# A change to a kernel

A Trainium2 kernel in raw Bass. Each change is traced through the code before it is run; then its result is given, and at the end why.

## The inputs

From the reference program:

~~~python
kernel_name = 'mk_conv_preact_d2_conv_nchw256_7aa2aa'
~~~

The reference program's inputs, by name, type and shape:

~~~text
x: float32 [8, 256, 128, 128]
L0_conv_w_embed: float32 [256, 256, 4, 4]
L0_conv_b_embed: float32 [256]
L0_conv_cpb_w1: float32 [512, 2]
L0_conv_cpb_b1: float32 [512]
L0_conv_cpb_w2: float32 [8, 512]
L0_conv_w_qkv: float32 [768, 256]
L0_conv_b_qkv: float32 [768]
L0_conv_w_proj: float32 [256, 256]
L0_conv_b_proj: float32 [256]
L0_conv_w_unembed: float32 [256, 256, 4, 4]
L0_conv_b_unembed: float32 [256]
L1_conv_w1: float32 [64, 256]
L1_conv_w2: float32 [256, 64]
~~~

## The kernel

This version passes the check below. Parts that the changes do not touch are left out, as marked.

~~~python
import concourse.bass as bass
from concourse import mybir
from contextlib import ExitStack
B, C, H, W = 8, 256, 128, 128
PT = 4
HP, WP_ = H // PT, W // PT
N = HP * WP_
NH_, HD = 8, 32
HID = C // 4
CPB = 512
REL = 2 * HP - 1
UB = (2 * HP - PT) * WP_
GN_EPS = 1e-5
def build(nc, a, plane_sums):
# ... lines 15 to 19 left out
    d_wu = nc.dram_tensor("split_unembed", [2, 4, 2, 128, 2, 2, 2, 128], f32, kind="Internal").ap()
    d_tab = nc.dram_tensor("bias_table", [2, NH_, REL * REL], f32, kind="Internal").ap()
# ... lines 22 to 26 left out
    with ctx:
        def region(*layouts):
            seen, most = {}, 0
            for layout in layouts:
                with ExitStack() as piece:
                    size = 0
                    for name, shape, dt in layout:
                        seen[name] = piece.enter_context(nc.sbuf_tensor(name, shape, dt))
                        k = 2 if dt == bf16 else 4
                        for s in shape[1:]:
                            k *= s
                        size += (k + 31) // 32 * 32
                    most = max(most, size)
            ctx.enter_context(nc.sbuf_tensor("hold_" + layouts[0][0][0], [128, most // 4], f32))
            return seen
        r = region(
# ... lines 43 to 46 left out
            [("raw", [128, 2, UB], f32), ("raw_h", [128, 2, UB], f32r), ("raw_l", [128, 2, UB], f32r),
             ("rel", [3, REL * REL], f32), ("hid", [128, 2, 512], f32), ("tab", [NH_, REL * REL], f32),
             ("tab_rev", [NH_, REL * REL], f32), ("cpb1", [3, CPB], f32), ("cpb2", [128, 4, NH_], f32),
             ("raw_m", [128, 2, UB], bf16), ("ident0", [128, 128], f32)])
        x1, bias_t, q_stack, k_stack = r["x1"], r["bias_t"], r["q_stack"], r["k_stack"]
        qk, qk_h, qk_l = r["qk"], r["qk_h"], r["qk_l"]
        pro = r
# ... lines 54 to 75 stand in the diff
        cos_h = sb("cos_h", [128, 32])
        bn = sb("bn", [128, 32, 6])
        neg_max = sb("neg_max", [16, 128], f32r)
        mx = sb("mx", [128, 2, 16])
        vec = sb("vec", [128, 64])
        b_embed, b_un, b_proj, b_v = (vec[:, 2 * i:2 * i + 2] for i in range(4))
# ... lines 82 to 86 left out
        spec = vec[:, 32:40].rearrange("p (o f) -> p o f", f=4)
# ... lines 88 to 91 left out
        mean, gneg = vec[:, 60:62], vec[:, 62:64]
        PS = [ctx.enter_context(nc.psum_tensor(f"wide{i}", [128, 1024], f32)) for i in range(3)]
        PB = [ctx.enter_context(nc.psum_tensor(f"bank{i}", [128, 512], f32)) for i in range(2)]
        small = PS[2]
        def sem(name):
            return ctx.enter_context(nc.semaphore(name))
        s = {}
# ... lines 99 to 111 stand in the diff
        block = ctx.enter_context(nc.Block())
        def positive(count):
            return not isinstance(count, int) or count > 0
        def max_tiles(step):
            return min(16, 2 * (step + 1) if step < 4 else step + 5)
# ... lines 117 to 135 left out
        def _(sp):
            def const(dst, src):
                sp.dma_start(dst, src).then_inc(s["const_in"], 16)
# ... lines 139 to 152 left out
            def raw_load(n):
                sl = n % 2
# ... lines 155 to 159 left out
                if n < 16:
                    w = a["w_embed"] if n < 8 else a["w_unembed"]
                    ch, p = divmod(n % 8, 4)
# ... lines 163 to 167 left out
                for i in range(4):
                    src = bass.AP(d_tab.tensor, ((1 - t) * NH_ + h) * REL * REL + i * REL,
# ... lines 170 to 172 left out
            def raw_store(n):
                sl = n % 2
# ... lines 175 to 178 left out
                hl = (pro["raw_h"][:, sl, :].bitcast(f32), pro["raw_l"][:, sl, :].bitcast(f32))
                ch, p = divmod(n % 8, 4)
                for t in range(2):
# ... lines 182 to 184 left out
                    elif n < 16:
                        src = hl[t][:, 0:1024].rearrange("c (q o k) -> c q o k", o=2, k=128)
# ... lines 187 to 190 left out
                    elif n < RAW_LOW:
                        sp.dma_start(d_bt[n - 16, :, t, :], hl[t]).then_inc(inc, 16)
                    elif t == 0:
                        sp.dma_start(d_mt[n - RAW_LOW], pro["raw_m"][:, sl, :]).then_inc(inc, 16)
# ... lines 195 to 204 left out
            for sl in range(2):
                sp.wait_ge(s[f"raw_out{sl}"], raw_out_total(sl, RAW))
            def load_stats(b, k):
                if k >= 2:
                    sp.wait_ge(s["chunk_done"], 16 * b + k - 1)
# ... lines 210 to 212 left out
                ch, kk = divmod(k, 8)
                src = x[b, ch * 128:ch * 128 + 128, kk * 16:kk * 16 + 16, :]
                sp.dma_start(dst.rearrange("c (h w) -> c h w", w=W), src).then_inc(inc, 16)
            def load_embed_x(b, k):
                if k >= 2:
                    sp.wait_ge(s["split_done"], 32 * b + 2 * (k - 2) + 2)
                else:
                    sp.wait_ge(s["chunk_done"], 16 * b + 15 + k)
                dst, inc = xs[:, k % 2, :], s[f"xs_in{k % 2}"]
                (ch, p), nh = divmod(k // 2, 4), k % 2
                src = xv[b, ch * 128:ch * 128 + 128, nh * 16:nh * 16 + 16, p, :]
                sp.dma_start(dst.rearrange("c (h w) -> c h w", w=W), src).then_inc(inc, 16)
            def load_embed_w(b, w):
                i, qp = divmod(w, 2)
# ... lines 227 to 249 stand in the diff
                        load_embed_w(b, 0)
                        load_embed_w(b, 1)
                    if k < 14:
                        load_embed_w(b, k + 2)
                        load_embed_w(b, k + 3)
                load_embed_x(b, k)
            def load_max_t(b, h):
                if h >= 2:
                    sp.wait_ge(s["max_done"], 64 * b + 8 * (h - 1))
                sp.dma_start(max_t[h % 2][:, :], d_mt[h]).then_inc(s[f"maxt_in{h % 2}"], 16)
            def load_bias(b, j):
                if j >= 2:
                    sp.wait_ge(s["score_mm"], 64 * b + 16 * (j - 1))
                for hd in range(2):
                    sp.dma_start(bias_t[:, j % 2, hd, :, :].bitcast(f32), d_bt[2 * j + hd]).then_inc(s[f"bias_in{j % 2}"], 16)
            def attention(b, nxt):
                sp.wait_ge(s["split_used"], 32 * b + 32)
                sp.dma_start(w_qkv[:, :, :], a["w_qkvt"].rearrange("(k p) o -> p k o", p=128)).then_inc(s["wqkv_in"], 16)
                sp.dma_start(w_proj[:, :, :], a["w_projt"].rearrange("(k p) o -> p k o", p=128)).then_inc(s["wqkv_in"], 16)
                if positive(128 * b):
                    sp.wait_ge(s["out_done"], 128 * b)
# ... lines 271 to 277 left out
                        for j in range(4):
                            sp.dma_start(stack[32 * t:32 * t + 32, 4 * (i % 2) + j, :].bitcast(f32),
                                         parts[t][32 * j:32 * j + 32, i, :].bitcast(f32)).then_inc(s["stack_in"], 16)
                sp.wait_ge(s["stack_in"], 768 * b + 768)
# ... lines 282 to 290 stand in the diff
                    if j in (1, 2):
                        load_bias(b, j + 1)
# ... lines 293 to 300 stand in the diff
                        load_un_w(b, 2)
                        load_un_w(b, 3)
                        sp.wait_ge(s["prob_used"], 64 * b + 64)
                        sp.wait_ge(s["max_done"], 64 * b + 64)
                    elif i >= 2:
                        load_un_w(b, 2 * i)
                        load_un_w(b, 2 * i + 1)
                    oh, p = divmod(i, 4)
                    sp.dma_start(x1r[:, oh, p], xv[b, oh * 128:oh * 128 + 128, :, p, :]).then_inc(s[f"xr_in{i}"], 16)
            def store(b, j):
                sp.wait_ge(s["final_done"], 8 * b + j + 1)
                oh, qt = divmod(j, 4)
# ... lines 313 to 322 stand in the diff
                embed(0, k)
            def batch(b, nxt):
                attention(b, nxt)
                unembed(b)
# ... lines 327 to 336 stand in the diff
        def _(pool):
            nc.gpsimd.memset(power, -0.5).then_inc(s["power_done"], 1)
            pool.wait_ge(s["power_done"], 1)
            def attention(b, nxt):
                pool.wait_ge(s["split_used"], 32 * b + 32)
# ... lines 342 to 344 left out
                if positive(128 * b):
                    pool.wait_ge(s["out_done"], 128 * b)
# ... lines 347 to 350 left out
            def rstd_x(b):
                pool.wait_ge(s["veps_done"], b + 1)
                nc.gpsimd.tensor_tensor(rstd, veps, power, ALU.pow).then_inc(s["rstd_done"], 1)
            def tail(b):
                pool.wait_ge(s["veps1_done"], b + 1)
                nc.gpsimd.tensor_tensor(rstd1, veps, power, ALU.pow).then_inc(s["rstd1_done"], 1)
                pool.wait_ge(s["gate_done"], b + 1)
                pool.nop().then_inc(s["passed"], 1)
                for j in range(8):
                    oh, qt = divmod(j, 4)
                    part = x1[:, oh, 4096 * qt:4096 * qt + 4096]
                    nc.gpsimd.tensor_scalar(part, part, scale1[:, oh:oh + 1], shift1[:, oh:oh + 1],
                                            ALU.mult, ALU.add).then_inc(s["final_done"], 1)
# ... lines 364 to 369 left out
        def _(act):
            act.wait_ge(s["const_in"], 16 * 13)
            nc.scalar.activation(ident[:, :], pro["ident0"][:, :], ACT.Identity).then_inc(s["ident_done"], 1)
            nc.scalar.activation(b_qks[:, 0:2], b_qk[:, 0:2], ACT.Identity, scale=SCALE).then_inc(s["ident_done"], 1)
            nc.scalar.activation(b_qks[:, 2:4], b_qk[:, 2:4], ACT.Identity).then_inc(s["ident_done"], 1)
            for n in range(RAW):
                sl = n % 2
                act.wait_ge(s[f"raw_in{sl}"], raw_in_total(n))
                if n >= 2:
                    act.wait_ge(s[f"raw_out{sl}"], raw_out_total(sl, n - 1))
                w = raw_width(n)
                dst = (pro["raw_h"] if n < RAW_LOW else pro["raw_m"])[:, sl, 0:w]
                nc.scalar.activation(dst, raw_part(n), ACT.Identity).then_inc(s["raw_h_done"], 1)
                if n < 16:
                    for i in range(2):
# ... lines 385 to 389 left out
                        nc.scalar.activation(pro["hid"][:, m % 2, 0:nb], PB[m % 2][:, 0:nb], ACT.Relu)\
                            .then_inc(s["hid_done"], 1)
            def normalise(b, k):
                sl, ch = k % 2, k // 8
                if k == 0:
                    act.wait_ge(s["coef_done"], b + 1)
# ... lines 396 to 401 stand in the diff
                    nc.scalar.activation(z[:, oh, :], PS[oh][:, :], ACT.Identity, bias=b_embed[:, oh:oh + 1])\
                        .then_inc(s["z_done"], 1)
                if positive(128 * b):
                    act.wait_ge(s["out_done"], 128 * b)
                for i in range(4):
                    act.wait_ge(s["qk_mm"], 4 * b + i + 1)
                    nc.scalar.activation(qk[:, i, :], PS[i % 2][:, :], ACT.Identity, bias=b_qks[:, i:i + 1],
                                         scale=SCALE if i < 2 else 1.0).then_inc(s["qk_done"], 1)
                for i in range(2):
                    act.wait_ge(s["v_mm"], 2 * b + i + 1)
# ... lines 412 to 447 stand in the diff
                    nc.scalar.activation(hidden, small[0:HID, 16:20], ACT.Relu).then_inc(s["hid1_done"], 1)
                else:
# ... lines 450 to 468 stand in the diff
            for k in range(16):
                normalise(0, k)
            def batch(b, nxt):
                attention(b)
                after(b, nxt)
            batches(act, batch)
        @block.vector
        def _(dve):
            def link(ins, name, value):
                ins.then_inc(s[name], 1)
                dve.wait_ge(s[name], value)
            dve.wait_ge(s["const_in"], 16 * 13)
            for n in range(RAW_LOW):
                sl = n % 2
                dve.wait_ge(s["raw_h_done"], n + 1)
                if n >= 2:
                    dve.wait_ge(s[f"raw_out{sl}"], raw_out_total(sl, n - 1))
                w = raw_width(n)
                nc.vector.tensor_tensor(pro["raw_l"][:, sl, 0:w], raw_part(n),
                                        pro["raw_h"][:, sl, 0:w].bitcast(f32), ALU.subtract).then_inc(s["raw_l_done"], 1)
# ... lines 489 to 498 left out
            nc.vector.tensor_tensor(b_proj, small[:, 0:2], b_proj, ALU.add).then_inc(s["prep"], 1)
            def stats_sum(b, k):
                sl, ch = k % 2, k // 8
                dve.wait_ge(s[f"xs_in{sl}"], 16 * (16 * b + k // 2 + 1))
                for i in range(4):
                    ins = nc.vector.bn_stats(bn[:, 4 * (k % 8) + i, :], xs[:, sl, 512 * i:512 * i + 512])
                ins.then_inc(s["chunk_done"], 1)
                if k % 8 == 7:
                    dve.wait_ge(s["chunk_done"], 16 * b + k + 1)
                    dve.nop().then_inc(s["passed"], 1)
                    link(nc.vector.bn_aggr(mv[:, ch, :], bn[:, :, :].rearrange("p n t -> p (n t)")),
                         "stat_done", 2 * b + ch + 1)
# ... lines 511 to 523 left out
                nc.vector.scalar_tensor_tensor(shift, mean, -1.0, rstd, ALU.mult, ALU.mult).then_inc(s["coef_done"], 1)
            def split(b, e):
                k, qp = divmod(e, 2)
                sl, hs = k % 2, e % 2
                src = xs[:, sl, :].rearrange("c (t q) -> c q t", q=PT)[:, 2 * qp:2 * qp + 2, :]
# ... lines 529 to 538 left out
            def attention(b, nxt):
# ... lines 540 to 544 left out
                def maximum(j, t):
# ... lines 546 to 550 left out
                    if positive(64 * b + 16 * j + t):
                        dve.wait_ge(s["max_done"], 64 * b + 16 * j + t)
                        dve.nop().then_inc(s["passed"], 1)
                    nc.vector.tensor_tensor_reduce(
                        out=dump[:, :], in0=PS[2][:, :], in1=max_t[h % 2][:, off:off + N], scale=1.0, scalar=-3.0e38,
                        op0=ALU.add, op1=ALU.max, accum_out=mx[:, j % 2, t:t + 1]).then_inc(s["max_done"], 1)
                def negate(j):
                    dve.wait_ge(s["tr_mm"], 4 * b + j + 1)
                    if positive(16 * (4 * b + j)):
                        dve.wait_ge(s["nmax_in"], 16 * (4 * b + j))
                    nc.vector.tensor_scalar(neg_max[:, :], PS[2][0:16, 0:128], -1.0, None, ALU.mult)\
                        .then_inc(s["nmax_done"], 1)
                def normalise(j, nh):
                    dve.wait_ge(s["prob_used"], 64 * b + 16 * j + 8 * nh + 8)
# ... lines 565 to 567 left out
                    for hd in range(2):
                        h = 2 * j + hd
                        ins = nc.vector.tensor_tensor(
                            z[32 * (h % 4):32 * (h % 4) + 32, h // 4, 512 * nh:512 * nh + 512],
                            PB[nh][64 * hd:64 * hd + 32, :], rows[64 * hd + 32:64 * hd + 64, :], ALU.mult)
                    ins.then_inc(s["o_done"], 1)
# ... lines 574 to 576 left out
                for j in range(4):
                    done = 0
                    for step in range(16):
                        if j < 3:
                            want = max_tiles(step)
                            while done < want:
                                maximum(j + 1, done)
                                done += 1
                        if step == 2 and j > 0:
                            normalise(j - 1, 1)
                        if step == 10:
# ... lines 588 to 595 stand in the diff
                for oh in range(2):
                    dve.wait_ge(s["z2h_done"], 2 * b + oh + 1)
                    nc.vector.scalar_tensor_tensor(z2[:, 1, oh, :], PS[oh][:, :], b_proj[:, oh:oh + 1],
                                                   z2[:, 0, oh, :].bitcast(f32), ALU.add, ALU.subtract)\
                        .then_inc(s["z2_done"], 1)
            def unembed(b):
                for g in range(32):
                    oh, p, q = g // 16, g // 4 % 4, g % 4
                    if q == 0:
                        dve.wait_ge(s[f"xr_in{g // 4}"], 16 * (b + 1))
                    dve.wait_ge(s["un_mm"], 32 * b + g + 1)
# ... lines 607 to 612 stand in the diff
                            ins = nc.vector.bn_stats(bn[:, 8 * p + i, :], x1r[:, oh, p, 4 * i:4 * i + 4, :])
                        ins.then_inc(s["bn_done"], 1)
                        dve.wait_ge(s["bn_done"], 8 * b + g // 4 + 1)
                        dve.nop().then_inc(s["passed"], 1)
                        if p == 3:
                            link(nc.vector.bn_aggr(mv[:, oh, :], bn[:, :, :].rearrange("p n t -> p (n t)")),
                                 "mv1_done", 2 * b + oh + 1)
            def gate_part(b, step):
# ... lines 621 to 623 left out
                elif step == 1:
                    group_var(b, "gv1_mm", "veps1_done", 6)
                elif step == 2:
                    dve.wait_ge(s["sums_in"], 16 * 32 * (b + 1))
                    dve.wait_ge(s["rstd1_done"], b + 1)
                    for n in range(8):
                        oh, f = divmod(n, 4)
# ... lines 631 to 640 stand in the diff
                elif step == 3:
                    dve.wait_ge(s["y2_mm"], b + 1)
                    link(nc.vector.tensor_reduce(gsum, small[:, 24:32].rearrange("p (o f) -> p o f", f=4), AX.X, ALU.add),
                         "gate_link", 5 * b + 1)
                    nc.vector.tensor_scalar(gneg, gsum, -0.25, 80.0, ALU.mult, ALU.min).then_inc(s["spec_done"], 1)
                else:
                    dve.wait_ge(s["gexp_done"], b + 1)
                    link(nc.vector.tensor_scalar(gexp, gexp, 1.0, None, ALU.add), "gate_link", 5 * b + 2)
                    link(nc.vector.reciprocal(gate, gexp), "gate_link", 5 * b + 3)
                    link(nc.vector.tensor_tensor(gr, gate, rstd1, ALU.mult), "gate_link", 5 * b + 4)
                    link(nc.vector.tensor_scalar(scale1, gr, 1.0, None, ALU.add), "gate_link", 5 * b + 5)
                    nc.vector.scalar_tensor_tensor(shift1, mean, -1.0, gr, ALU.mult, ALU.mult).then_inc(s["gate_done"], 1)
            def after(b, nxt):
                for k in range(16):
# ... lines 655 to 661 stand in the diff
            coefficients(0)
            for e in range(32):
                split(0, e)
            def batch(b, nxt):
                attention(b, nxt)
# ... lines 667 to 670 left out
        def _(pe):
# ... lines 672 to 674 left out
            for n in range(16):
                for i in range(2):
# ... lines 677 to 681 left out
                    nc.tensor.matmul(PB[m % 2][:, 0:nb], pro["cpb1"][:, 128 * kt:128 * kt + 128],
                                     pro["rel"][:, 512 * cb:512 * cb + nb], start=True, stop=True).then_inc(s["hid_mm"], 1)
# ... lines 684 to 689 left out
            for oh in range(2):
                for ch in range(2):
                    ins = nc.tensor.matmul(small[:, oh:oh + 1], w_proj[:, ch, 128 * oh:128 * oh + 128], b_v[:, ch:ch + 1],
                                           start=ch == 0, stop=ch == 1)
            ins.then_inc(s["bp_mm"], 1)
            def tiny(after_, value, rhs, col, done):
                pe.wait_ge(s[after_], value)
                nc.tensor.matmul(small[:, col:col + 2], group[:, :], rhs, start=True, stop=True).then_inc(s[done], 1)
            def embed_sub(b, e):
                k, qp = divmod(e, 2)
# ... lines 700 to 707 left out
                wr = w_ring[:, w % 4, :].rearrange("c (t q o) -> c t q o", t=2, o=C)
                for q in range(2):
                    for oh in range(2):
                        for t, (wt, xt) in enumerate(((0, 0), (0, 1), (1, 0))):
                            ins = nc.tensor.matmul(PS[oh][:, 512 * nh:512 * nh + 512], wr[:, wt, q, 128 * oh:128 * oh + 128],
# ... lines 713 to 716 left out
            def attention(b, nxt):
                pe.wait_ge(s["z_done"], 2 * b + 2)
                pe.wait_ge(s["wqkv_in"], 32 * b + 48)
                for i in range(4):
# ... lines 721 to 723 left out
                    for nh in range(2):
                        for ch in range(2):
                            ins = nc.tensor.matmul(PS[i % 2][:, 512 * nh:512 * nh + 512], w_qkv[:, ch, col:col + 128],
                                                   z[:, ch, 512 * nh:512 * nh + 512], start=ch == 0, stop=ch == 1)
                    ins.then_inc(s["qk_mm"], 1)
                for i in range(2):
                    pe.wait_ge(s["qk_done"], 4 * b + 3 + i)
                    for t in range(4):
                        mt = 4 * i + t
                        for ch in range(2):
                            ins = nc.tensor.matmul(PS[i][:, 256 * t:256 * t + 256], z[:, ch, 128 * mt:128 * mt + 128],
                                                   w_qkv[:, ch, 512:768], start=ch == 0 , stop=ch == 1)
                    ins.then_inc(s["v_mm"], 1)
                def score_max(j, t):
# ... lines 738 to 741 left out
                    for mh in range(2):
                        ins = nc.tensor.matmul(PS[2][:, 512 * mh:512 * mh + 512], q_stack[0:96, h, 128 * nt:128 * nt + 128],
# ... lines 744 to 747 left out
                    nc.tensor.transpose(PS[2][0:16, 0:128], mx[:, j % 2, :], ident[:, :].bitcast(f32)).then_inc(s["tr_mm"], 1)
                def scores(j, step):
# ... lines 750 to 753 left out
                    else:
                        pe.wait_ge(s["v_done"], 2 * b + 2)
                    off = (HP - 4 - 4 * mt) * WP_ + 512 * nh
                    for hd in range(2):
                        h = 2 * j + hd
                        at = PS[n % 2][:, 512 * hd:512 * hd + 512]
                        nc.tensor.matmul(at, k_stack[0:97, h, 128 * mt:128 * mt + 128],
                                         q_stack[0:97, h, 512 * nh:512 * nh + 512], start=True, stop=False)
                        for t in range(2):
                            ins = nc.tensor.matmul(at, ident[:, :], bias_t[:, j % 2, hd, t, off:off + 512],
                                                   start=False, stop=t == 1)
                    ins.then_inc(s["score_mm"], 1)
                def values(j, step):
                    nh, mt = divmod(step, 8)
                    n = 16 * j + step
                    pe.wait_ge(s["exp_done"], 64 * b + n + 1)
                    if mt == 0 and n >= 16:
                        pe.wait_ge(s["o_done"], 8 * b + 2 * (j - 1) + nh + 1)
                    for hd in range(2):
                        ins = nc.tensor.matmul(PB[nh][64 * hd:64 * hd + 64, :], v[:, mt, 2 * j + hd, :],
                                               prob[:, n % 2, 512 * hd:512 * hd + 512], start=mt == 0, stop=mt == 7)
                    ins.then_inc(s["prob_used"], 1)
# ... lines 776 to 781 left out
                for j in range(4):
                    pe.wait_ge(s[f"bias_in{j % 2}"], 32 * (2 * b + j // 2 + 1))
                    pe.wait_ge(s["nmax_in"], 16 * (4 * b + j + 1))
                    done = 0
                    for step in range(16):
                        scores(j, step)
                        if j < 3:
# ... lines 789 to 794 stand in the diff
                        if step or j:
# ... lines 796 to 801 stand in the diff
                    tiny("stat_done", 2 * b + 4, mv[:, :, 0], 0, "gm_mm")
                    tiny("dev_done", 4 * b + 8, var, 2, "gv_mm")
                pe.wait_ge(s["o_done"], 8 * b + 8)
                for oh in range(2):
                    for nh in range(2):
                        for ch in range(2):
                            ins = nc.tensor.matmul(PS[oh][:, 512 * nh:512 * nh + 512], w_proj[:, ch, 128 * oh:128 * oh + 128],
                                                   z[:, ch, 512 * nh:512 * nh + 512], start=ch == 0, stop=ch == 1)
                    ins.then_inc(s["proj_mm"], 1)
# ... lines 811 to 817 stand in the diff
                    pe.wait_ge(s["x1_done"], 32 * b + g - 1)
                pe.wait_ge(s[f"w_in{sl}"], 16 * (8 * b + 4 + w // 4 + 1))
                wr = w_ring[:, sl, :].rearrange("c (t k q o) -> c t k q o", t=2, k=2, q=2)
                for nh in range(2):
                    for ch in range(2):
                        for t, (wt, zt) in enumerate(((0, 0), (0, 1), (1, 0))):
                            ins = nc.tensor.matmul(PS[g % 2][:, 512 * nh:512 * nh + 512], wr[:, wt, ch, q % 2, :],
                                                   z2[:, zt, ch, 512 * nh:512 * nh + 512],
# ... lines 826 to 841 stand in the diff
                elif step == 1:
# ... lines 843 to 849 stand in the diff
                else:
                    pe.wait_ge(s["hid1_done"], b + 1)
                    for oh in range(2):
                        ins = nc.tensor.matmul(small[:, 24 + 4 * oh:28 + 4 * oh], mlp2[:, 128 * oh:128 * oh + 128], hidden,
# ... lines 854 to 871 stand in the diff
            tiny("dev_done", 4, var, 2, "gv_mm")
            for e in range(32):
                embed_sub(0, e)
            def batch(b, nxt):
                attention(b, nxt)
                after(b, nxt)
            batches(pe, batch)
def kernel(**inputs):
# ... lines 880 to 889 left out
    g = {k: np.asarray(v) for k, v in inputs.items()}
    c = np.ascontiguousarray
    def columns(vec):
        return c(vec.reshape(-1, 128).T)
    ah, aw = dct_rows(H), dct_rows(W)
# ... lines 895 to 900 stand in the diff
        "w_embed": c(g["L0_conv_w_embed"].transpose(1, 2, 3, 0)).reshape(C, PT, PT * C),
        "w_unembed": c(g["L0_conv_w_unembed"].transpose(0, 2, 3, 1)).reshape(C, PT, PT * C),
        "w_qkvt": c(g["L0_conv_w_qkv"].T), "w_projt": c(g["L0_conv_w_proj"].T),
        "b_embed": columns(g["L0_conv_b_embed"]), "b_unembed": columns(g["L0_conv_b_unembed"]),
        "b_proj": columns(g["L0_conv_b_proj"]), "b_v": columns(g["L0_conv_b_qkv"][2 * C:]),
        "b_qk": columns(g["L0_conv_b_qkv"][:2 * C]),
        "cpb_w1t": c(g["L0_conv_cpb_w1"].T), "cpb_b1": g["L0_conv_cpb_b1"].reshape(1, CPB),
        "cpb_w2t": c(g["L0_conv_cpb_w2"].T),
# ... lines 909 to 915 stand in the diff
    aps = {k: nc.dram_tensor("in_" + k, v.shape, mybir.dt.from_np(v.dtype), kind="ExternalInput").ap()
           for k, v in arrays.items()}
    aps["out"] = nc.dram_tensor("x_out", (B, C, H, W), mybir.dt.float32, kind="ExternalOutput").ap()
    build(nc, aps, sums)
    res = run_bass_kernel_spmd(nc, [{"in_" + k: v for k, v in arrays.items()}], core_ids=[0])
    return res.results[0]["x_out"]
~~~

## The check

Each version is built for the chip and then run in the instruction-level simulator with its race detector on. The run must end, and the outputs must be finite and agree with the reference within bounds. A version can fail by a data race, a semaphore race, a deadlock, NaN or inf, wrong values, a read of memory that it has not written, or a refusal by the build. The simulator fills memory that was never written with NaN and refuses most reads of bytes that still belong to an earlier tile. The race detector takes semaphore waits and drains, with what follows from them, as order. Queue order serves between TensorE's matmuls and transposes, except in the row-tile case below; on another engine it does not order a compute instruction's write after an earlier compute instruction's read, whatever the distance. It also counts as data races, when nothing orders them, two engines on one PSUM bank and 32-partition quadrant, reads included; two matmuls from different row tiles of one tiling mode into one bank and quadrant; and two Pool instructions in which different Q7 cores both read or both write the same 16 partitions, the cores being counted from each operand's start partition. A wait on an engine's compute instruction covers its earlier compute instructions. Most reads of SBUF or PSUM bytes last written under another tensor's name are refused, padding included.

## Change 1, to the kernel above

~~~diff
--- before.py
+++ after.py
@@ -54,22 +54,25 @@
         x1v = x1[:, :, :].rearrange("c o (hp p wp q) -> c o p q hp wp", p=PT, wp=WP_, q=PT)
         x1r = x1[:, :, :].rearrange("c o (hp p w) -> c o p hp w", p=PT, w=W)
         xs = region([("x_stream", [128, 2, 2048], f32)])["x_stream"]
-        r = region([("x1_rows", [128, 2, 8, W], f32)], [("mlp1", [128, 2, HID], f32), ("mlp2", [HID, C], f32)])
-        x1t, mlp1, mlp2 = r["x1_rows"], r["mlp1"], r["mlp2"]
+        r = region([("x_rows", [128, 2, 8, W], f32)],
+                   [("basis", [128, 8, 4 * PT * PT], f32), ("mlp1", [128, 2, HID], f32), ("mlp2", [HID, C], f32),
+                    ("zf", [128, 2, 2, 4 * PT * PT], f32r)])
+        x_rows, basis, mlp1, mlp2, zf = r["x_rows"], r["basis"], r["mlp1"], r["mlp2"], r["zf"]
         r = region([("x_split", [128, 2, 2, 2, 512], f32r)],
                    [("prob", [128, 2, 1024], f32), ("v", [128, 8, NH_, 2 * HD], f32)],
                    [("pad", [128, 2048], f32), ("z2", [128, 2, 2, N], f32r)])
         x_split, prob, v, z2 = r["x_split"], r["prob"], r["v"], r["z2"]
         r = region([("w_ring", [128, 4, 1024], f32r)],
-                   [("w_qkv", [128, 2, 3 * C], f32), ("w_proj", [128, 2, C], f32), ("max_t1", [128, UB], bf16)])
-        w_ring, w_qkv, w_proj = r["w_ring"], r["w_qkv"], r["w_proj"]
+                   [("w_qkv", [128, 2, 3 * C], f32), ("dump", [128, N], bf16), ("max_t1", [128, UB], bf16),
+                    ("w_proj", [128, 2, C], f32), ("unit_rows", [128, 512], f32)])
+        w_ring, w_qkv, w_proj, dump, unit_rows = r["w_ring"], r["w_qkv"], r["w_proj"], r["dump"], r["unit_rows"]
         max_t = [pro["max_t0"], r["max_t1"]]
-        z = region([("z", [128, 2, N], f32)])["z"]
-        rows = region([("rows", [128, 512], f32)])["rows"]
-        r = region([("row_sums", [128, 2, 2, W], f32)], [("dump", [128, N], bf16)])
-        row_sums, dump = r["row_sums"], r["dump"]
+        r = region([("z", [128, 2, N], f32)], [("z2t", [128, 8, C], f32)])
+        z, z2t = r["z"], r["z2t"]
         def sb(name, shape, dt=f32):
             return ctx.enter_context(nc.sbuf_tensor(name, shape, dt))
+        rows = sb("rows", [128, 512])
+        row_sums = sb("row_sums", [128, 2, 2, W])
         ident = sb("ident", [128, 128], f32r)
         group = sb("group", [128, 128])
         cos_w = sb("cos_w", [128, 2, W])
@@ -99,13 +102,13 @@
         for name in (
             "const_in raw_in0 raw_in1 raw_out0 raw_out1 tab_out xs_in0 xs_in1 w_in0 w_in1 w_in2 w_in3 "
             "wqkv_in stack_in bias_in0 bias_in1 maxt_in0 maxt_in1 nmax_in "
-            "xr_in0 xr_in1 xr_in2 xr_in3 xr_in4 xr_in5 xr_in6 xr_in7 rows_in sums_in mlp_in out_done "
+            "xr_in0 xr_in1 xr_in2 xr_in3 xr_in4 xr_in5 xr_in6 xr_in7 rows_in0 rows_in1 sums_in gate_in out_done "
             "ident_done raw_h_done raw_l_done hid_mm hid_done tab_mm tab_done rev_done bp_mm prep "
-            "split_used qk_mm v_mm smax_mm tr_mm score_mm prob_used proj_mm un_mm rows_mm "
+            "split_used qk_mm v_mm smax_mm tr_mm score_mm prob_used proj_mm un_mm rows_mm z2t_mm zf_mm wu_used "
             "gm_mm gv_mm gm1_mm gv1_mm y1_mm y2_mm "
-            "norm_done z_done qk_done v_done exp_done z2h_done rows_done hid1_done gexp_done "
+            "norm_done z_done qk_done v_done exp_done z2h_done rows_done z2t_done zfh_done hid1_done gexp_done "
             "h_done split_done qkh_done qks_done max_done nmax_done recip_done o_done z2_done x1_done bn_done "
-            "chunk_done stat_done dev_done veps_done coef_done mv1_done dev1_done veps1_done spec_link spec_done gate_link gate_done "
+            "chunk_done stat_done dev_done veps_done coef_done mv1_done dev1_done veps1_done spec_link spec_done zf_done gate_link gate_done "
             "ones_done kone_done power_done rstd_done rstd1_done final_done passed"
         ).split():
             s[name] = sem(name)
@@ -227,23 +230,35 @@
                 if w >= 4:
                     sp.wait_ge(s["split_used"], 32 * b + 4 * (i - 2) + 3 + qp)
                 elif not first(b):
-                    last = 12 + (w + 1) % 4
-                    sp.wait_ge(s["un_mm"], 32 * (b - 1) + 2 * last + 2)
+                    sp.wait_ge(s["wu_used"], 32 * (b - 1) + 2 * (12 + w) + 2)
                 else:
                     sp.wait_ge(s["bp_mm"], 1)
                 sp.dma_start(w_ring[:, w % 4, :].bitcast(f32), d_we[i, qp].rearrange("c t w -> c (t w)"))\
                     .then_inc(s[f"w_in{w % 4}"], 16)
             def load_un_w(b, w):
                 if w >= 4:
-                    sp.wait_ge(s["un_mm"], 32 * b + 2 * (w - 4) + 2)
-                elif w in (1, 2):
+                    sp.wait_ge(s["wu_used"], 32 * b + 2 * (w - 4) + 2)
+                elif w == 0:
+                    sp.wait_ge(s["v_mm"], 2 * b + 2)
+                elif w == 1:
+                    sp.wait_ge(s["max_done"], 64 * b + 64)
+                elif w == 2:
                     sp.wait_ge(s["proj_mm"], 2 * b + 2)
-                elif w == 3:
-                    sp.wait_ge(s["max_done"], 64 * b + 64)
+                else:
+                    sp.wait_ge(s["sums_in"], 16 * (32 * b + 32))
                 (oh, p), qp = divmod(w // 2, 4), w % 2
-                sl = (w + 3) % 4
-                sp.dma_start(w_ring[:, sl, :].bitcast(f32), d_wu[oh, p, qp].rearrange("c t k q o -> c (t k q o)"))\
-                    .then_inc(s[f"w_in{sl}"], 16)
+                sp.dma_start(w_ring[:, w % 4, :].bitcast(f32), d_wu[oh, p, qp].rearrange("c t k q o -> c (t k q o)"))\
+                    .then_inc(s[f"w_in{w % 4}"], 16)
+            def load_unit(b, n):
+                if n == 0:
+                    if positive(b):
+                        sp.wait_ge(s["y2_mm"], b)
+                for j in range(2):
+                    if n > 0:
+                        sp.wait_ge(s["rows_mm"], 32 * b + 2 * n + j - 1)
+                    c0 = 16 * n + 8 * j
+                    sp.dma_start(x_rows[:, j, :, :], x[b, c0:c0 + 8, :, :].rearrange("c h w -> h c w"))\
+                        .then_inc(s[f"rows_in{j}"], 16)
             def embed(b, k):
                 if k % 2 == 0:
                     if k == 0:
@@ -282,9 +297,7 @@
                 load_bias(b, 0)
                 load_bias(b, 1)
                 for j in range(4):
-                    sp.wait_ge(s["nmax_done"], 4 * b + j + 1)
-                    sp.dma_start(q_stack[96:97, 2 * j:2 * j + 2, :].bitcast(f32),
-                                 neg_max[:, :].bitcast(f32)).then_inc(s["nmax_in"], 16)
+                    load_unit(b, 4 * j)
                     if j < 3:
                         load_max_t(b, 2 * j + 2)
                         load_max_t(b, 2 * j + 3)
@@ -293,8 +306,15 @@
                     if nxt:
                         for k in range(4 * j, 4 * j + 4):
                             load_stats(b + 1, k)
+                    if j == 3:
+                        load_un_w(b, 0)
+                    for n in range(4 * j + 1, 4 * j + 4):
+                        load_unit(b, n)
             def unembed(b):
-                load_un_w(b, 0)
+                sp.wait_ge(s["rows_mm"], 32 * b + 32)
+                sp.dma_start(basis[:, :, :], a["basis"]).then_inc(s["gate_in"], 16)
+                sp.dma_start(mlp1[:, :, :], a["w1t"].rearrange("(k p) o -> p k o", p=128)).then_inc(s["gate_in"], 16)
+                sp.dma_start(mlp2[:, :], a["w2t"]).then_inc(s["gate_in"], 16)
                 for i in range(8):
                     if i == 0:
                         load_un_w(b, 1)
@@ -313,10 +333,6 @@
                 sp.dma_start(out[b, oh * 128:oh * 128 + 128, 32 * qt:32 * qt + 32, :],
                              x1[:, oh, 4096 * qt:4096 * qt + 4096].rearrange("c (h w) -> c h w", w=W))\
                     .then_inc(s["out_done"], 16)
-            def mlp_weights(b):
-                sp.wait_ge(s["rows_mm"], 16 * b + 16)
-                sp.dma_start(mlp1[:, :, :], a["w1t"].rearrange("(k p) o -> p k o", p=128)).then_inc(s["mlp_in"], 16)
-                sp.dma_start(mlp2[:, :], a["w2t"]).then_inc(s["mlp_in"], 16)
             for k in range(16):
                 load_stats(0, k)
             for k in range(16):
@@ -327,10 +343,8 @@
                 for k in range(16):
                     if nxt:
                         embed(b + 1, k)
-                    if k == 10:
-                        mlp_weights(b)
-                for j in range(8):
-                    store(b, j)
+                    if k >= 8:
+                        store(b, k - 8)
             batches(sp, batch)
             sp.wait_ge(s["out_done"], 128 * B)
         @block.gpsimd
@@ -396,6 +410,10 @@
                 act.wait_ge(s[f"xs_in{sl}"], 16 * (16 * b + 8 + k // 2 + 1))
                 nc.scalar.activation(xs[:, sl, :], xs[:, sl, :], ACT.Identity, bias=shift[:, ch:ch + 1],
                                      scale=rstd[:, ch:ch + 1]).then_inc(s["norm_done"], 1)
+            def move_max(b, j):
+                act.wait_ge(s["nmax_done"], 4 * b + j + 1)
+                act.dma_start(q_stack[96:97, 2 * j:2 * j + 2, :].bitcast(f32),
+                              neg_max[:, :].bitcast(f32)).then_inc(s["nmax_in"], 16)
             def attention(b):
                 for oh in range(2):
                     act.wait_ge(s["split_used"], 32 * b + 32)
@@ -412,36 +430,41 @@
                     nc.scalar.activation(v[:, 4 * i:4 * i + 4, :, 0:HD],
                                          PS[i][:, :].rearrange("p (t h d) -> p t h d", t=4, d=HD), ACT.Identity)\
                         .then_inc(s["v_done"], 1)
+                move_max(b, 0)
                 for n in range(64):
                     act.wait_ge(s["score_mm"], 64 * b + n + 1)
                     if n >= 2:
                         act.wait_ge(s["prob_used"], 64 * b + n - 1)
                     nc.scalar.activation(prob[:, n % 2, :], PS[n % 2][:, :], ACT.Exp).then_inc(s["exp_done"], 1)
+                    if n % 16 == 13 and n < 48:
+                        move_max(b, n // 16 + 1)
+                    if n % 16 >= 12:
+                        unit_out(b, 4 * (n // 16) + n % 16 - 12)
                 for oh in range(2):
                     act.wait_ge(s["proj_mm"], 2 * b + oh + 1)
                     nc.scalar.activation(z2[:, 0, oh, :], PS[oh][:, :], ACT.Identity, bias=b_proj[:, oh:oh + 1])\
                         .then_inc(s["z2h_done"], 1)
-            def load_rows(b, n):
-                oh, cu = divmod(n, 8)
-                act.wait_ge(s["x1_done"], 32 * b + 16 * (oh + 1))
-                if n == 0:
-                    if positive(b):
-                        act.wait_ge(s["y2_mm"], b)
-                for k in range(16):
-                    c = cu + 8 * k
-                    act.dma_start(x1t[:, k // 8, k % 8, :], x1[c:c + 1, oh, :].rearrange("c (h w) -> c h w", w=W))\
-                        .then_inc(s["rows_in"], 16)
-            def unit(b, n):
-                act.wait_ge(s["rows_mm"], 16 * b + n + 1)
-                if n + 1 < 16 and n != 7:
-                    load_rows(b, n + 1)
-                if positive(16 * (32 * b + 2 * n)):
+            def unit_out(b, n):
+                act.wait_ge(s["rows_mm"], 2 * (16 * b + n) + 2)
+                if n > 0:
                     act.wait_ge(s["sums_in"], 16 * (32 * b + 2 * n))
-                nc.scalar.activation(rows[:, :], PB[n % 2][:, :], ACT.Identity).then_inc(s["rows_done"], 1)
+                elif positive(b):
+                    act.wait_ge(s["spec_done"], 2 * b)
+                nc.scalar.activation(unit_rows[:, :], PS[2][:, 512:1024], ACT.Identity).then_inc(s["rows_done"], 1)
                 act.wait_ge(s["rows_done"], 16 * b + n + 1)
-                oh, cu = divmod(n, 8)
+                oh, cu = divmod(16 * n, 128)
                 for u in range(2):
-                    act.dma_start(row_sums[cu:cu + 121:8, oh, u, :], rows[u:u + 97:32, :]).then_inc(s["sums_in"], 16)
+                    act.dma_start(row_sums[cu:cu + 16, oh, u, :], unit_rows[u:u + 97:32, :]).then_inc(s["sums_in"], 16)
+            def z2_turned(b):
+                for i, src in enumerate((PS[2][:, :], PB[0][:, :], PB[1][:, :])):
+                    act.wait_ge(s["z2t_mm"], 3 * b + i + 1)
+                    t0 = (0, 4, 6)[i]
+                    t1 = (4, 6, 8)[i]
+                    nc.scalar.activation(z2t[:, t0:t1, :].rearrange("p t k -> p (t k)"), src, ACT.Identity)\
+                        .then_inc(s["z2t_done"], 1)
+                act.wait_ge(s["zf_mm"], b + 1)
+                nc.scalar.activation(zf[:, 0, :, :].rearrange("p k f -> p (k f)"), PB[1][:, 0:128], ACT.Identity)\
+                    .then_inc(s["zfh_done"], 1)
             def gate_steps(b, step):
                 if step == 0:
                     act.wait_ge(s["y1_mm"], b + 1)
@@ -450,19 +473,13 @@
                     act.wait_ge(s["spec_done"], 2 * b + 2)
                     nc.scalar.activation(gexp, gneg, ACT.Exp).then_inc(s["gexp_done"], 1)
             def after(b, nxt):
-                load_rows(b, 0)
-                for n in range(8):
-                    unit(b, n)
+                z2_turned(b)
                 for k in range(16):
                     if nxt:
                         normalise(b + 1, k)
-                    if k == 1:
-                        load_rows(b, 8)
-                    if 2 <= k < 10:
-                        unit(b, k + 6)
-                    if k == 13:
+                    if k == 5:
                         gate_steps(b, 0)
-                    if k == 15:
+                    if k == 8:
                         gate_steps(b, 1)
             act.wait_ge(s["ident_done"], 3)
             act.wait_ge(s["prep"], 1)
@@ -588,8 +605,8 @@
                             normalise(j, 0)
                         if j < 3 and step == 13:
                             negate(j + 1)
-                        if nxt and step % 4 == 3:
-                            stats_sum(b + 1, 4 * j + step // 4)
+                        if nxt and step in (2, 5, 8, 11):
+                            stats_sum(b + 1, 4 * j + step // 3)
                 normalise(3, 1)
                 if nxt:
                     coefficients(b + 1)
@@ -607,6 +624,11 @@
                     at = x1v[:, oh, p, q]
                     nc.vector.scalar_tensor_tensor(at, PS[g % 2][:, :].rearrange("c (h w) -> c h w", w=WP_),
                                                    b_un[:, oh:oh + 1], at, ALU.add, ALU.add).then_inc(s["x1_done"], 1)
+                    if g == 1:
+                        dve.wait_ge(s["zfh_done"], b + 1)
+                        nc.vector.tensor_tensor(zf[:, 1, :, :].rearrange("p k f -> p (k f)"), PB[1][:, 0:128],
+                                                zf[:, 0, :, :].rearrange("p k f -> p (k f)").bitcast(f32),
+                                                ALU.subtract).then_inc(s["zf_done"], 1)
                     if q == 3:
                         dve.wait_ge(s["x1_done"], 32 * b + g + 1)
                         for i in range(8):
@@ -631,10 +653,14 @@
                         u, vv = divmod(f, 2)
                         link(nc.vector.tensor_tensor_reduce(
                             out=rows[:, 0:W], in0=row_sums[:, oh, u, :], in1=cos_w[:, vv, :], scale=1.0, scalar=0.0,
-                            op0=ALU.mult, op1=ALU.add, accum_out=spec[:, oh, f:f + 1]), "spec_link", 12 * b + n + 1)
+                            op0=ALU.mult, op1=ALU.add, accum_out=spec[:, oh, f:f + 1]), "spec_link", 14 * b + n + 1)
+                    dve.wait_ge(s["wu_used"], 32 * b + 32)
+                    spec_all = vec[:, 32:40]
+                    link(nc.vector.tensor_tensor(spec_all, PB[0][:, 0:8], spec_all, ALU.add), "spec_link", 14 * b + 9)
+                    link(nc.vector.tensor_tensor(gneg, b_un, mean, ALU.subtract), "spec_link", 14 * b + 10)
                     for f in range(4):
-                        link(nc.vector.scalar_tensor_tensor(spec[:, :, f], mean, -plane_sums[f], spec[:, :, f],
-                                                            ALU.mult, ALU.add), "spec_link", 12 * b + 9 + f)
+                        link(nc.vector.scalar_tensor_tensor(spec[:, :, f], gneg, plane_sums[f], spec[:, :, f],
+                                                            ALU.mult, ALU.add), "spec_link", 14 * b + 11 + f)
                     for oh in range(2):
                         ins = nc.vector.tensor_scalar(spec[:, oh, :], spec[:, oh, :], rstd1[:, oh:oh + 1], None, ALU.mult)
                     ins.then_inc(s["spec_done"], 1)
@@ -655,7 +681,7 @@
                     if nxt:
                         split(b + 1, 2 * k)
                         split(b + 1, 2 * k + 1)
-                    for step in {1: (0,), 3: (1,), 11: (2,), 15: (3, 4)}.get(k, ()):
+                    for step in {1: (0,), 3: (1,), 5: (2,), 7: (3,), 9: (4,)}.get(k, ()):
                         gate_part(b, step)
             for k in range(16):
                 stats_sum(0, k)
@@ -789,6 +815,8 @@
                             want = max_tiles(step)
                             if done == 0:
                                 pe.wait_ge(s["nmax_done"], 4 * b + j + 1)
+                            if done == 0 and j > 0:
+                                pe.wait_ge(s["rows_done"], 16 * b + 4 * j)
                             while done < want:
                                 score_max(j + 1, done)
                                 done += 1
@@ -796,6 +824,8 @@
                             values(*divmod(16 * j + step - 1, 16))
                         if j < 3 and step == 13:
                             transpose_max(j + 1)
+                        if step >= 12:
+                            unit(b, 4 * j + step - 12)
                 values(3, 15)
                 if nxt:
                     pe.wait_ge(s["nmax_done"], 4 * b + 4)
@@ -811,7 +841,7 @@
             def un_group(b, g):
                 oh, p, q = g // 16, g // 4 % 4, g % 4
                 w = 2 * (g // 4) + q // 2
-                sl = (w + 3) % 4
+                sl = w % 4
                 if g < 2:
                     pe.wait_ge(s["z2_done"], 2 * b + 2)
                 else:
@@ -826,16 +856,51 @@
                                                    start=ch == 0 and t == 0, stop=ch == 1 and t == 2)
                 ins.then_inc(s["un_mm"], 1)
             def unit(b, n):
-                pe.wait_ge(s["rows_in"], 256 * (16 * b + n + 1))
-                if n >= 2:
-                    pe.wait_ge(s["rows_done"], 16 * b + n - 1)
+                if n > 0:
+                    pe.wait_ge(s["rows_done"], 16 * b + n)
+                if n < 12:
+                    pe.wait_ge(s["max_done"], 64 * b + 16 * (n // 4) + 32)
                 for j in range(2):
+                    pe.wait_ge(s[f"rows_in{j}"], 16 * (16 * b + n + 1))
                     for i in range(2):
                         t = 2 * j + i
-                        ins = nc.tensor.matmul(PB[n % 2][32 * t:32 * t + 32, :], cos_h[:, :],
-                                               x1t[:, j, 4 * i:4 * i + 4, :].rearrange("h c w -> h (c w)"),
+                        ins = nc.tensor.matmul(PS[2][32 * t:32 * t + 32, 512:1024], cos_h[:, :],
+                                               x_rows[:, j, 4 * i:4 * i + 4, :].rearrange("h c w -> h (c w)"),
                                                start=True, stop=True)
-                ins.then_inc(s["rows_mm"], 1)
+                    ins.then_inc(s["rows_mm"], 1)
+            def turn_z2(b):
+                pe.wait_ge(s["z2_done"], 2 * b + 2)
+                pe.wait_ge(s["rows_done"], 16 * b + 16)
+                for t in range(8):
+                    at = PS[2][:, C * t:C * t + C] if t < 4 else PB[(t - 4) // 2][:, C * (t % 2):C * (t % 2) + C]
+                    for ch in range(2):
+                        for hl in range(2):
+                            ins = nc.tensor.matmul(at[:, 128 * ch:128 * ch + 128], z2[:, hl, ch, 128 * t:128 * t + 128],
+                                                   ident[:, :], start=hl == 0, stop=hl == 1)
+                    if t in (3, 5, 7):
+                        ins.then_inc(s["z2t_mm"], 1)
+            def z2_sums(b):
+                pe.wait_ge(s["z2t_done"], 3 * b + 3)
+                pe.wait_ge(s["gate_in"], 48 * b + 48)
+                for ch in range(2):
+                    for t in range(8):
+                        ins = nc.tensor.matmul(PB[1][:, 64 * ch:64 * ch + 64], z2t[:, t, 128 * ch:128 * ch + 128],
+                                               basis[:, t, :], start=t == 0, stop=t == 7)
+                ins.then_inc(s["zf_mm"], 1)
+            def y_sums(b, g):
+                oh, p, q = g // 16, g // 4 % 4, g % 4
+                sl = g // 2 % 4
+                if g == 0:
+                    pe.wait_ge(s["zf_done"], b + 1)
+                wr = w_ring[:, sl, :].rearrange("c (t k q o) -> c t k q o", t=2, k=2, q=2)
+                at = PB[0][:, 4 * oh:4 * oh + 4]
+                f = 4 * (g % 16)
+                for ch in range(2):
+                    for t, (wt, zt) in enumerate(((0, 0), (0, 1), (1, 0))):
+                        ins = nc.tensor.matmul(at, wr[:, wt, ch, q % 2, :], zf[:, zt, ch, f:f + 4],
+                                               start=g % 16 == 0 and ch == 0 and t == 0,
+                                               stop=g % 16 == 15 and ch == 1 and t == 2)
+                ins.then_inc(s["wu_used"], 1)
             def gate_mm(b, step):
                 if step == 0:
                     tiny("mv1_done", 2 * b + 2, mv[:, :, 0], 4, "gm1_mm")
@@ -843,7 +908,6 @@
                     tiny("dev1_done", 4 * b + 4, var, 6, "gv1_mm")
                 elif step == 2:
                     pe.wait_ge(s["spec_done"], 2 * b + 1)
-                    pe.wait_ge(s["mlp_in"], 32 * b + 32)
                     for ch in range(2):
                         ins = nc.tensor.matmul(small[0:HID, 16:20], mlp1[:, ch, :], spec[:, ch, :], start=ch == 0, stop=ch == 1)
                     ins.then_inc(s["y1_mm"], 1)
@@ -854,18 +918,20 @@
                                                start=True, stop=True)
                     ins.then_inc(s["y2_mm"], 1)
             def after(b, nxt):
+                turn_z2(b)
                 for g in range(32):
                     un_group(b, g)
-                    if g >= 18 and g % 2 == 0 and (g - 18) // 2 < 7:
-                        unit(b, (g - 18) // 2)
-                unit(b, 7)
+                    if g == 1:
+                        z2_sums(b)
+                    if g >= 4:
+                        y_sums(b, g - 4)
+                for g in range(28, 32):
+                    y_sums(b, g)
                 for k in range(16):
                     if nxt:
                         embed_sub(b + 1, 2 * k)
                         embed_sub(b + 1, 2 * k + 1)
-                    if 1 <= k < 9:
-                        unit(b, k + 7)
-                    for step in {0: (0,), 2: (1,), 12: (2,), 14: (3,)}.get(k, ()):
+                    for step in {0: (0,), 2: (1,), 4: (2,), 6: (3,)}.get(k, ()):
                         gate_mm(b, step)
             pe.wait_ge(s["prep"], 1)
             tiny("stat_done", 2, mv[:, :, 0], 0, "gm_mm")
@@ -895,6 +961,7 @@
     cos_h = np.zeros((H, 32), np.float32)
     cos_h[:, 0:2] = ah.T
     r = (np.arange(REL, dtype=np.float32) - np.float32(HP - 1)) / np.float32(HP - 1)
+    grid = np.einsum("uhp,vwq->hwpquv", ah.reshape(2, HP, PT), aw.reshape(2, WP_, PT)).reshape(8, 128, 4 * PT * PT)
     rel = np.stack([np.repeat(r, REL), np.tile(r, REL), np.ones(REL * REL, np.float32)])
     arrays = {
         "x": g["x"],
@@ -909,7 +976,7 @@
         "w1t": c(g["L1_conv_w1"].T), "w2t": c(g["L1_conv_w2"].T),
         "identity": np.eye(128, dtype=np.float32),
         "group_mean": np.kron(np.eye(16, dtype=np.float32), np.full((8, 8), 0.125, np.float32)),
-        "cos_h": cos_h, "cos_w": c(np.broadcast_to(aw[None], (128, 2, W))), "rel": rel,
+        "basis": c(grid.transpose(1, 0, 2)), "cos_h": cos_h, "cos_w": c(np.broadcast_to(aw[None], (128, 2, W))), "rel": rel,
     }
     sums = [float(ah[u].astype(np.float64).sum() * aw[w].astype(np.float64).sum()) for u in range(2) for w in range(2)]
     nc = bacc.Bacc("TRN2", target_bir_lowering=False, num_devices=1)
~~~

### Trace

1. The hunks in order.
 - Regions: `x_rows` shares bytes with `basis`, `mlp1`, `mlp2`, `zf`. `dump` moves into the `w_ring` region, and `unit_rows` is new there. `z2t` shares with `z`. `rows` and `row_sums` become plain tensors.
 - Semaphores: `rows_in` splits into two, `mlp_in` becomes `gate_in`, and `z2t_mm`, `zf_mm`, `wu_used`, `z2t_done`, `zfh_done`, `zf_done` are added.
 - SP: `load_embed_w` and `load_un_w` wait on new counts with slot `w % 4`. `load_unit` is new. The max move leaves for ACT. Gate loads go into `unembed`. `store(b, k - 8)` moves inside the embed loop.
 - ACT: `move_max`, `unit_out`, `z2_turned`; gate steps at k = 5 and 8.
 - DVE: stats at steps 2, 5, 8, 11; `zf` low part at g == 1; spectrum sums renumbered; gate parts at k = 1, 3, 5, 7, 9.
 - PE: `unit` inside attention on `PS[2][:, 512:1024]`, `turn_z2`, `z2_sums`, `y_sums`; gate matmuls at k = 0, 2, 4, 6.
 - Host: `basis` array.

2. `w_ring` layout in bytes per partition: `w_qkv` 0–6144, `dump` 6144–8192, `max_t1` 8192–12032 (UB = 1920, two bytes each), `w_proj` 12032–14080, `unit_rows` 14080–16128. Slots are 4096 each. Does each unembed load cover its tenants? w = 0 waits `v_mm` 2b+2, the last read of `w_qkv`. w = 1 waits `max_done` 64b+64, the last use of `dump`. w = 2 waits `proj_mm`, which covers the `w_proj` piece, with `max_t1` already covered by the `max_done` wait. w = 3 waits `sums_in` 16*(32b+32), the last DMA out of `unit_rows`. All four slots are covered.

3. `load_embed_w` for w < 4 waits `wu_used` 32(b-1)+2*(12+w)+2. For w = 0 that is 26, after groups 24 and 25, the users of unembed weight 12 in slot 0. `y_sums` for a group follows its `un_group` on PE, so that matmul is covered too. The count is right.

4. Units in attention. Does bank 1 of `PS[2]` meet another engine? For j = 0, `unit(0)` at step 12 waits `max_done` 64b+32; the 16 tiles for j = 0 plus 16 for j = 1 give 32, all issued by step 11. `transpose_max` and `negate` touch columns 0:128, the other bank. The next `score_max` waits `rows_done` 16b+4j, so ACT has finished reading. The four matmuls of a unit write partitions 0–127, so the whole-bank read has written data.

5. Can SP starve the units? At j = 0, SP issues `load_unit(0)`, max loads, `load_stats` 0..3, then units 1..3. `load_stats(3)` waits `chunk_done` for two chunks, reached at DVE step 5. `load_unit(4)` at j = 1 waits `rows_mm` 32b+7, from `unit(3)` at step 15 of j = 0. `load_max_t(4)` follows at once, and its count `max_done` 64b+24 is met. ACT's `move_max(b, 1)` after exp 13 waits `nmax_done` 2; PE issues that transpose before `unit(1)`. No cycle arises here.

6. Row sums: t = 2j+i holds channels 4t..4t+3 of 16, so the DMA from partitions u, u+32, u+64, u+96 fills `row_sums[cu:cu + 16]` in channel order. Legal and consistent.

7. The gate operands: `basis`, `mlp1`, `mlp2` are loaded after `rows_mm` 32b+32, so `x_rows` is no longer read. `gate_in` 48b+48 is awaited by `z2_sums`, and the later gate matmuls follow it on PE. `zf` is written by ACT then DVE, with `zf_done` before `y_sums`.

8. The moved stores. SP now runs
 `if nxt: embed(b + 1, k)`
 `if k >= 8: store(b, k - 8)`.
 At k = 8 it issues chunk 8 through `load_embed_x`, then `store(b, 0)`, which begins with `sp.wait_ge(s["final_done"], 8 * b + j + 1)`, here 8b+1. Who raises it? Pool's `tail`, after `pool.wait_ge(s["gate_done"], b + 1)`. `gate_done` is raised only by the last branch of `gate_part`, step 4.

9. When does DVE run step 4? Its loop is `split(b + 1, 2 * k)`, `split(b + 1, 2 * k + 1)`, then `for step in {1: (0,), 3: (1,), 5: (2,), 7: (3,), 9: (4,)}.get(k, ())`. Step 4 comes at k = 9, after splits 18 and 19.

10. What do those splits need? `k, qp = divmod(e, 2)` gives chunk 9, and `src = xs[:, sl, :]` reads slot 1. The wait lines of `split` are left out, but its input is the normalised chunk. ACT's `normalise(b + 1, 9)` needs `xs_in1` at 16*(16(b+1)+8+4+1), the increment of chunk 9's load. Does SP load chunk 9 earlier? `embed` runs weights ahead, but x only as `load_embed_x(b, k)`, one chunk per k. Chunk 9 is therefore issued at SP k = 9, behind the blocked `store(b, 0)`.

11. Does anything break the ring? SP waits on Pool, Pool on DVE's gate, DVE on chunk 9, and chunk 9 on SP. No other printed line issues that load. ACT's gate step 1 is at k = 8 and PE's step 3 at k = 6, so both can proceed; only DVE's last step lies one chunk too late. The old code placed the stores after the whole loop, where this ring could not close. It arises whenever `nxt` holds, hence already after the first of the 8 batches; a last batch without `nxt` would escape.

12. Weighing: the data paths traced in steps 2–7 close. The ring in steps 8–11 depends on no timing. The forecast is that the run stops in the first batch's tail, with SP on `final_done`, Pool on `gate_done`, and DVE waiting for an x chunk that is never issued.

Verdict before the run: it deadlocks (chance of passing: 4 in 100).

### Result

The version deadlocked.

~~~text
DeadlockException: Deadlock detected!
simulate(): machine quiescent with 12 timeline(s) still parked — deadlock:
  Core 0: DVE waits for ACT, ACT waits for SP, SP waits for PL, PL waits for DVE.
  The program has branches, so an instruction said to be still to come may never run.
  Core 0: DVE is stuck at I-4616 (EventSemaphore, just before kernel.py:552): norm_done (Sem161) is 25 and must be >= 26. ACT I-2425 (Activation, kernel.py:411) would add 1, but ACT is stuck at it; 22 more instructions would add to it.
  Core 0: ACT is stuck at I-2425 (Activation, kernel.py:411): xs_in1 (Sem107) is 448 and must be >= 464. SP I-732 (DMACopy, kernel.py:227) would add 16, but comes 1 instruction after I-730, where SP is stuck; 19 more instructions would add to it.
  Core 0: SP is stuck at I-730 (DMACopy, kernel.py:333): final_done (Sem201) is
~~~

## Trying a fix

Steps 8–11 found it: DVE lacks `norm_done` 26, ACT lacks `xs_in1` 464 (chunk 9), and SP stands one instruction short, on `final_done`, where the message is cut. Gate step 4 must need no chunk beyond 8; moving it keeps the early stores.

~~~diff
--- before.py
+++ after.py
@@ -682,5 +682,5 @@
                         split(b + 1, 2 * k)
                         split(b + 1, 2 * k + 1)
-                    for step in {1: (0,), 3: (1,), 5: (2,), 7: (3,), 9: (4,)}.get(k, ()):
+                    for step in {1: (0,), 3: (1,), 5: (2,), 7: (3,), 8: (4,)}.get(k, ()):
                         gate_part(b, step)
             for k in range(16):
~~~

Chunk 8 is issued before `store(b, 0)`. DVE step 4 then needs only `gexp_done`, which ACT raises at k = 8 from step 3's `spec_done`, so Pool and SP can go on. Later stores need only Pool. No count or space changes. The main risk is a fault in later batches that the deadlock hid, around reused `w_ring` slots or left-out lines; the printed waits appear to cover them. Chance of passing: 84 in 100.

The patched version passed the check.

The pass confirms that gate step 4 after chunk 8 breaks the ring with the stores still at k = 8; it proves nothing of a chip, where the patched version was not run. It cures the fault, with no wait added. "Must need no chunk beyond 8" holds only while `store(b, 0)` stays there: by the printed order, starting the stores at k = 9 would break this ring too (not run).

## Why change 1 failed

The rule comes from the code and the message: a queue that stands in a wait issues nothing behind it, so no load needed to raise the awaited count may stand there. Before the change, `for j in range(8):` with `store(b, j)` came after the whole `embed` loop and kept this. The same waits would hang a chip (not run); the Trainium skill's page on hangs lists an unsatisfiable set of semaphore waits as a cause.

The trace in hindsight. The forecast was right. Steps 8 to 11 decided it, and they hold: the store at k = 8 against gate part 4 at k = 9. Step 10 rested on the left-out wait of `split`; the message settles it, as DVE waits for the `norm_done` count that ACT's activation for chunk 9 would raise. The message cuts off at `final_done`, so Pool's stop on `gate_done` in step 12 is likely, from the code and "PL waits for DVE". "First batch's tail" fits the printed counts, which are those of batch 0 with chunks 0 to 8 of batch 1; 448 also holds batch 1's eight statistics loads into slot 1. The patched version keeps the stores where the change put them.

To carry over. When a change moves a blocking store into a loop that also issues loads on the same queue, find the iteration that each engine on the way to the awaited count must reach, and check that every load of that queue needed by then was issued before the store.
